# A change to a kernel

A Trainium2 kernel in raw Bass. Each change is traced through the code before it is run; then its result is given, and at the end why.

## The inputs

From the reference program:

~~~python
kernel_name = 'mk_lm_tower_d1_tok_ids1024_r4_df337a'
~~~

The reference program's inputs, by name, type and shape:

~~~text
x: int32 [8, 512]
L0_tok_weight: float32 [8000, 256]
L0_attn_w_aq: float32 [256, 8, 128]
L0_attn_w_ak: float32 [256, 8, 128]
L0_attn_w_av: float32 [256, 8, 128]
L0_attn_w_ao: float32 [8, 128, 256]
L0_ffn_Wr: float32 [256, 8]
L0_ffn_W1: float32 [8, 256, 1024]
L0_ffn_b1: float32 [8, 1024]
L0_ffn_W2: float32 [8, 1024, 256]
L0_ffn_b2: float32 [8, 256]
~~~

## The kernel

This version passes the check below. Parts that the changes do not touch are left out, as marked.

~~~python
import concourse.bass as bass
from concourse import mybir
from concourse.alu_op_type import AluOpType as ALU
from contextlib import ExitStack
F32 = mybir.dt.float32
F32R = mybir.dt.float32r
BF16 = mybir.dt.bfloat16
I32 = mybir.dt.int32
ACT = mybir.ActivationFunctionType
AX = mybir.AxisListType
P = 128
B, T, M = 8, 512, 256
H, D = 8, 128
VOCAB = 8000
N = B * T
TB = T // P
KT = M // P
NB = N // P
E, DI, TOPK = 8, 1024, 1024
EPS = 1e-5
ROWS = [(3, 0, 0, 0), (2, 1, 0, 512), (0, 1, 384, 896), (1, 0, 0, 1024)]
P_COL = {ib: col for ib, _, _, col in ROWS}
# ... lines 23 to 25 left out
T_FILLS = [([(2, 2), (2, 3), (3, 3)], 896), ([(0, 0), (0, 1), (0, 2), (0, 3)], 0),
           ([(1, 1), (1, 2), (1, 3)], 512)]
V_SLOT = {0: [0, 1], 1: [2], 2: [3], 3: [4], 4: [5], 5: [6], 6: [7], 7: []}
def build_attention(nc, a, ident, h2, x2, wr, shared):
    ctx = ExitStack()
    with ctx:
        def sb(name, shape, dt=F32):
            return ctx.enter_context(nc.sbuf_tensor(name, shape, dt))
# ... lines 34 to 39 left out
        neg_half = sb("neg_half", [P, TB])
# ... lines 41 to 50 left out
        xT = [sb(f"xT_{p}", [P, KT, T], F32R) for p in ("hi", "lo")]
# ... lines 52 to 74 left out
        def after(eng, name, count):
            if isinstance(count, int) and count <= 0:
                return
            eng.wait_ge(s[name], count)
# ... lines 79 to 92 left out
        def _(sp):
# ... lines 94 to 104 left out
            def store_h2(b):
                after(sp, "r_evac", b + 1)
                sp.dma_start(out_b[:, bass.ds(b * TB, TB), :], h2[:]).then_inc(s["h2_out"], 16)
# ... lines 108 to 124 left out
        def _(pool):
            nc.gpsimd.memset(neg_half[:], -0.5).then_inc(s["consts"], 1)
# ... lines 127 to 152 left out
            def norm(b, h, ks):
                alone(pool)
                for k in ks:
                    ib, _, _, col = ROWS[k]
                    pr = prob[:, h % 2, col:col + (ib + 1) * P]
                    nc.gpsimd.tensor_scalar(pr, pr, row_inv[:, h % 2, k:k + 1], 1.0,
                                            ALU.mult, ALU.mult).then_inc(s["norm_done"], 1)
            def add(b, h, x):
# ... lines 161 to 170 left out
                nc.gpsimd.tensor_tensor(cos[:], cos[:], sin[:], ALU.add).then_inc(s[f"{x}_add"], 1)
            def low(b, h, x):
                n = b * H + h
                cos, out = (q_cos, qT) if x == "q" else (k_cos, kT)
                after(pool, f"{x}_hi", n + 1)
                nc.gpsimd.tensor_tensor(out[1][:, h % 2, :], cos[:], out[0][:, h % 2, :].bitcast(F32),
                                        ALU.subtract).then_inc(s[f"{x}_lo"], 1)
# ... lines 178 to 206 left out
        def _(act):
            def hi_of(out, in_, name):
                nc.scalar.activation(out, in_, ACT.Copy).then_inc(s[name], 1)
# ... lines 210 to 216 left out
            def exp(b, h, k):
                n = b * H + h
                ib, bk, pc, col = ROWS[k]
# ... lines 220 to 222 left out
                nc.scalar.activation(pr, pr, ACT.Exp,
                                     bias=row_min[:, h % 2, k:k + 1], scale=-1.0,
                                     accum_out=row_sum[:, h % 2, k:k + 1]).then_inc(s["exp_done"], 1)
            def t_high(b, h, f):
                n = b * H + h
                pairs, col = T_FILLS[f]
# ... lines 229 to 294 left out
        def _(dve):
# ... lines 296 to 335 left out
            def t_low(b, h, f):
                n = b * H + h
                pairs, col = T_FILLS[f]
# ... lines 339 to 341 left out
            def minimum(b, h, k):
                n = b * H + h
                ib, bk, pc, col = ROWS[k]
                w = (ib + 1) * P
                nc.vector.tensor_tensor_reduce(prob[:, h % 2, col:col + w], s_ps[bk][:, pc:pc + w],
                                               mask_row[:, T - w:T], scale=-1.0 / D, scalar=3e38,
                                               op0=ALU.add, op1=ALU.min,
                                               accum_out=row_min[:, h % 2, k:k + 1])\
# ... lines 350 to 374 left out
            def normalise2(b, blocks):
# ... lines 376 to 378 left out
                for tb in blocks:
                    nc.vector.tensor_scalar(
                        x2[:, bass.ds(b * TB + tb, 1), :].rearrange("p o m -> p (o m)"),
                        h2[:, tb, :], mean_var2[:, tb, 0:1], rstd2[:, tb:tb + 1],
                        ALU.subtract, ALU.mult).then_inc(s["x2_ready"], 1)
# ... lines 384 to 460 left out
        def _(pe):
            PARTS = [(0, 0), (0, 1), (1, 0)]
# ... lines 463 to 490 left out
            def values(b, h, i):
# ... lines 492 to 494 left out
                products(proj_ps[i][:], [([t[:, kt, jb * P:(jb + 1) * P] for t in xT],
                                          [w[:, kt, g * 512:(g + 1) * 512] for w in w_qkv["v"]])
                                         for kt in range(KT)]).then_inc(s["v_proj"], 1)
            def scores(b, h, ks):
                n = b * H + h
                for k in ks:
                    ib, bk, pc, _ = ROWS[k]
# ... lines 502 to 506 left out
            def turn(b, h, f):
                n = b * H + h
                after(pe, "o_lo" if f == 1 else "t_lo", n if f == 1 else 3 * n + f // 2)
                for c, (jb, ib) in enumerate(T_FILLS[f][0]):
                    col = P_COL[ib] + jb * P
                    last = nc.tensor.transpose(t_ps[f][:, c * P:(c + 1) * P],
                                               prob[:, h % 2, col:col + P], ident[:])
# ... lines 514 to 591 left out
LIST_A = 32
CH = TOPK // P
HALF = 512
DT = DI // P
ROW = M + E
def build_middle(nc, a, ident, h2, x2, wr, score, score_rows, shared):
    ctx = ExitStack()
    with ctx:
        def sb(name, shape, dt=F32):
            return ctx.enter_context(nc.sbuf_tensor(name, shape, dt))
        def ps(name, shape=(P, 512)):
            return ctx.enter_context(nc.psum_tensor(name, list(shape), F32))
        NG = NB // TB
        EB = NB // 16
        top, total_e = sb("r_top", [P, NB]), sb("r_total", [P, NB])
        logit = sb("r_logit", [P, NB, E])
        stats, mean_var = sb("r_stats", [P, TB, 6]), sb("r_mean_var", [P, TB, 2])
        rstd, neg_half = sb("r_rstd", [P, TB]), sb("r_neg_half", [P, TB])
        groups_f, groups = sb("groups_f", [P, 2, P]), sb("groups", [P, 2, P], BF16)
        expert_i, expert_f = sb("expert_i", [P, E, P // E], I32), sb("expert_f", [P, P])
        own_i, own_f = sb("own_i", [P, 1], I32), sb("own_f", [P, 1])
        x2_flat = x2[:].rearrange("p b m -> p (b m)")
        taken = [0]
        def from_x2(size):
            taken[0] += size
            return x2_flat[:, taken[0] - size:taken[0]]
# ... lines 618 to 634 stand in the diff
        place_a, place_b = sb("place_a", [P, E, NB], I32), sb("place_b", [P, E, NB], I32)
        at_a, at_b = sb("at_a", [P, E, NB], BF16), sb("at_b", [P, E, NB], BF16)
        iota_i = sb("iota_i", [P, LIST_A], I32)
        iota32 = sb("iota32", [P, LIST_A], BF16)
        blk_i = sb("blk_i", [P, NB], I32)
        blk_no = sb("blk_no", [P, NB], BF16)
        tok_i = sb("tok_i", [P, 1], I32)
        tok_no = sb("tok_no", [P, 1])
        hot_a = sb("hot_a", [P, NB, LIST_A], BF16)
        hot_b = sb("hot_b", [P, NB, 3, LIST_A], BF16)
        list_tok = sb("list_tok", [LIST_A, LIST_A])
        list_f = sb("list_f", [LIST_A, LIST_A])
        tokens = [sb(f"tokens{e}", [P, CH], I32) for e in range(E)]
        raw1, raw2 = sb("raw1", [P, KT, DI]), sb("raw2", [P, DT, M])
        w1 = [[sb(f"w1_{i}{p}", [P, KT, DI], F32R) for p in ("hi", "lo")] for i in range(2)]
        w2 = [[sb(f"w2_{i}{p}", [P, DT, M], F32R) for p in ("hi", "lo")] for i in range(2)]
        b1_rows = sb("b1_rows", [E * DT, P])
        b1 = sb("b1", [P, E * DT])
        b1_e = [sb(f"b1_e{i}", [P, DT]) for i in range(2)]
        b2 = from_x2(E * M).rearrange("p (e m) -> p e m", m=M)
        got = [from_x2(CH * ROW).rearrange("p (c m) -> p c m", m=ROW) for i in range(2)]
        gate = [sb(f"gate{i}", [P, CH]) for i in range(2)]
        xT = [[sb(f"e_xT{i}{p}", [P, KT, TOPK], F32R) for p in ("hi", "lo")] for i in range(2)]
        hid = sb("hid", [P, 2, HALF])
        hT = [sb(f"hT_{p}", [P, 4, HALF], F32R) for p in ("hi", "lo")]
        y = [sb(f"y{i}", [P, TB, M]) for i in range(2)]
        up_ps = [ps("up0"), ps("up1")]
        y_ps = [[ps("y00"), ps("y01")], [ps("y10"), ps("y11")]]
        x_ps, l_ps = ps("x_ps"), ps("l_ps")
        r_xT = [y[i][:].rearrange("p (k t) m -> p k (t m)", k=KT) for i in range(2)]
        r_lT = [hid[0:E, i, :] for i in range(2)]
        r_x_ps = y_ps
# ... lines 667 to 673 stand in the diff
        block = ctx.enter_context(nc.Block())
        def after(eng, name, count):
            if isinstance(count, int) and count <= 0:
                return
            eng.wait_ge(s[name], count)
        def alone(eng):
            eng.sem_inc(s["e_apart"], 1)
        STEPS = 2 * DT
        RING = 4
        LAG = 2
        def experts(eng, body):
            for e in range(E):
                body(e, e % 2, e + 1 < E, e + 2 < E)
        def wide(x):
            return x.unsqueeze(2).to_broadcast([P, E, NB])
        @block.sync
        def _(sp):
            def load(e):
                after(sp, "w_lo2", 2 * e)
                sp.dma_start(raw1[:], a["w1"][e].rearrange("(t p) n -> p t n", p=P))\
                    .then_inc(s["raw_in"], 16)
                sp.dma_start(raw2[:], a["w2"][e].rearrange("(t p) m -> p t m", p=P))\
                    .then_inc(s["raw_in"], 16)
            sp.dma_start(groups_f[:], a["groups"][:, :, :]).then_inc(s["c_in"], 16)
            sp.dma_start(b1_rows[:], a["b1"].rearrange("e (t p) -> (e t) p", p=P))\
                .then_inc(s["c_in"], 16)
            load(0)
            sp.wait_ge(s["x2_ready"], NB)
            sp.dma_start(a["rows"].rearrange("(b p) m -> p b m", p=P)[:, NB - TB:NB, 0:M],
                         x2[:, NB - TB:NB, :]).then_inc(s["x2_out"], 16)
# ... lines 704 to 708 left out
            sp.dma_start(b2, a["b2"].rearrange("(o e) m -> o e m", o=1).to_broadcast([P, E, M]))\
                .then_inc(s["b2_in"], 16)
            experts(sp, lambda e, i, more, more2: load(e + 1) if more else None)
            for half in range(2):
                sp.wait_ge(s[f"added{half}"], 16 * TB * E)
        @block.gpsimd
        def _(pool):
            nc.gpsimd.memset(neg_half[:], -0.5).then_inc(s["r_const"], 1)
            nc.gpsimd.iota(expert_i[:], [[1, E], [0, P // E]], base=0, channel_multiplier=0)\
                .then_inc(s["c_const"], 1)
            nc.gpsimd.iota(tok_i[:], [[1, 1]], base=0, channel_multiplier=1)\
                .then_inc(s["c_const"], 1)
            pool.wait_ge(s["r_const"], 1)
            pool.wait_ge(s["r_aggr"], 1)
            nc.gpsimd.tensor_scalar(rstd[:], mean_var[:, :, 1], EPS, None, ALU.add)\
                .then_inc(s["r_eps"], 1)
            pool.wait_ge(s["r_eps"], 1)
            nc.gpsimd.tensor_tensor(rstd[:], rstd[:], neg_half[:], ALU.pow)\
                .then_inc(s["r_rstd"], 1)
            nc.gpsimd.iota(iota_i[:], [[1, LIST_A]], base=0, channel_multiplier=0)\
                .then_inc(s["c_const"], 1)
# ... lines 730 to 740 stand in the diff
                after(pool, "gate_ready", e - 1)
                alone(pool)
                for c in range(CH):
                    pool.indirect_dma_start(got[i][:, c, :], None, a["rows"][:, :],
                                            bass.IndirectOffsetOnAxis(tokens[e][:, c:c + 1], 0))\
                        .then_inc(s[f"rows_in{c // TB}{i}"], 16)
            def add(e, i, half):
# ... lines 748 to 751 left out
                for c in range(TB):
                    nc.gpsimd.tensor_scalar(y[half][:, c, :], y[half][:, c, :],
                                            gate[i][:, TB * half + c:TB * half + c + 1], 1.0,
                                            ALU.mult, ALU.mult).then_inc(s["y_gated"], 1)
# ... lines 756 to 758 left out
                for c in range(TB):
                    after(pool, "y_gated", TB * u + c + 1)
                    alone(pool)
                    pool.indirect_dma_start(a["out"][:, :],
                                            bass.IndirectOffsetOnAxis(
                                                tokens[e][:, TB * half + c:TB * half + c + 1], 0),
                                            y[half][:, c, :], None, compute_op=ALU.add)\
# ... lines 766 to 771 left out
            def body(e, i, more, more2):
                if e > 0:
                    add(e - 1, 1 - i, 1)
                if more2:
                    gather(e + 2, i)
                add(e, i, 0)
            experts(pool, body)
            add(E - 1, 1, 1)
        @block.vector
        def _(dve):
            step = [0]
            def chained(ins):
                step[0] += 1
                ins.then_inc(s["c_step"], 1)
                dve.wait_ge(s["c_step"], step[0])
# ... lines 787 to 792 left out
            def first_low(which, half):
                raw, w = ((raw1, w1), (raw2, w2))[which]
                n = (KT, DT)[which] // 2
                rows = slice(half * n, (half + 1) * n)
                dve.wait_ge(s["w_hi0"], 2 * which + half + 1)
                last = nc.vector.tensor_tensor(w[0][1][:, rows, :], raw[:, rows, :],
                                               w[0][0][:, rows, :].bitcast(F32), ALU.subtract)
                if half:
                    last.then_inc(s["w_lo2"], 1)
            for tb in range(TB):
                last = nc.vector.bn_stats(stats[:, tb, :], h2[:, tb, :])
            chained(last)
# ... lines 805 to 809 left out
            dve.wait_ge(s["r_rstd"], 1)
            for tb in range(TB):
                nc.vector.tensor_scalar(x2[:, NB - TB + tb, :], h2[:, tb, :], mean_var[:, tb, 0:1],
                                        rstd[:, tb:tb + 1], ALU.subtract, ALU.mult)\
                    .then_inc(s["x2_ready"], 1)
            for g in range(2, NG):
                copy_half(g)
                if g == 2:
                    dve.wait_ge(s["c_in"], 32)
                    dve.wait_ge(s["c_const"], 2)
                    nc.vector.tensor_scalar(own_i[:], tok_i[:], 4, None, ALU.logical_shift_right)
                    nc.vector.tensor_copy(tok_no[:], tok_i[:])
                    chained(nc.vector.tensor_copy(expert_f[:],
                                                  expert_i[:].rearrange("p e j -> p (e j)")))
                    chained(nc.vector.tensor_copy(own_f[:], own_i[:]))
                    chained(nc.vector.tensor_scalar(expert_f[:], expert_f[:], own_f[:, 0:1], None,
                                                    ALU.is_equal))
                    nc.vector.tensor_copy(groups[:, 0, :], expert_f[:])
                    nc.vector.tensor_tensor(groups[:, 1, :], expert_f[:], groups_f[:, 1, :], ALU.mult)\
                        .then_inc(s["c_groups"], 1)
                if g == 3:
# ... lines 831 to 837 stand in the diff
                    first_low((g - 4) // 2, g % 2)
            dve.wait_ge(s["r_logits_done"], NG)
            chained(nc.vector.tensor_reduce(top[:], r_l_ps, AX.X, ALU.max))
            nc.vector.tensor_tensor(logit[:], r_l_ps, top[:].unsqueeze(2).to_broadcast([P, NB, E]),
                                    ALU.subtract).then_inc(s["r_exp"], 1)
            dve.wait_ge(s["r_exp"], 2)
            chained(nc.vector.tensor_reduce(total_e[:], logit[:], AX.X, ALU.add))
            chained(nc.vector.reciprocal(total_e[:], total_e[:]))
            nc.vector.tensor_tensor(score[:].rearrange("p e b -> p b e"), logit[:],
                                    total_e[:].unsqueeze(2).to_broadcast([P, NB, E]), ALU.mult)\
                .then_inc(s["r_score"], 1)
            nc.vector.tensor_tensor(score_rows[:], logit[:],
                                    total_e[:].unsqueeze(2).to_broadcast([P, NB, E]), ALU.mult)\
# ... lines 851 to 861 stand in the diff
                                                       cand[:, k:k + 1].bitcast(F32), None,
# ... lines 863 to 912 stand in the diff
                wide_iota = iota32[:].unsqueeze(1).to_broadcast([P, NB, LIST_A])
                def spread(x):
                    return x[:, bass.ds(e, 1), :].rearrange("p o b -> p (o b)").unsqueeze(2)\
                        .to_broadcast([P, NB, LIST_A])
                nc.vector.tensor_tensor(hot_a[:], spread(at_a), wide_iota, ALU.is_equal)
                nc.vector.tensor_tensor(hot_b[:, :, 0, :], spread(at_b), wide_iota, ALU.is_equal)\
                    .then_inc(s["l_chain"], 1)
                dve.wait_ge(s["l_chain"], e * 3 + (chain0 + 1))
                nc.vector.tensor_scalar(hot_b[:, :, 1, :], hot_b[:, :, 0, :], tok_no[:, 0:1], None,
                                        ALU.mult)
                nc.vector.tensor_tensor(hot_b[:, :, 2, :], hot_b[:, :, 0, :],
                                        blk_no[:].unsqueeze(2).to_broadcast([P, NB, LIST_A]),
                                        ALU.mult).then_inc(s["hot_ready"], 1)
            def write_list(e, i):
                after(dve, "listed", e + 1)
                nc.vector.tensor_copy(list_tok[:], l_ps[0:LIST_A, 0:LIST_A]).then_inc(s["l_chain"], 1)
                dve.wait_ge(s["l_chain"], e * 3 + (chain0 + 2))
                nc.vector.scalar_tensor_tensor(list_f[:], l_ps[0:LIST_A, LIST_A:2 * LIST_A], float(P),
                                               list_tok[:], ALU.mult, ALU.add)\
                    .then_inc(s["l_chain"], 1)
                dve.wait_ge(s["l_chain"], e * 3 + (chain0 + 3))
                for q in range(P // LIST_A):
                    last = nc.vector.tensor_copy(
                        tokens[e][q * LIST_A:(q + 1) * LIST_A, :],
                        list_f[:].rearrange("a (c q) -> a q c", q=P // LIST_A)[:, q, :])
                last.then_inc(s["tok_ready"], 1)
            def low(out, in_, hi, name):
                nc.vector.tensor_tensor(out, in_, hi.bitcast(F32), ALU.subtract)\
                    .then_inc(s[name], 1)
            def split_weights(e, i, which):
                raw, w = ((raw1, w1), (raw2, w2))[which]
                after(dve, "w_hi2", 2 * (e - 1) + which + 1)
                low(w[i][1][:], raw[:], w[i][0][:], "w_lo2")
            def first_bias(e, i):
                after(dve, "b1_ready", e + 1)
                after(dve, "h_hi", STEPS * (e - 1))
                nc.vector.tensor_scalar(b1_e[i][:], b1[:, bass.ds(e * DT, DT)], 1.0, None, ALU.mult)\
                    .then_inc(s["b1_ready"], 1)
            def gates(e, i):
# ... lines 952 to 954 left out
                nc.vector.tensor_scalar(gate[i][:],
                                        got[i][:, :, bass.ds(e + M, 1)].rearrange("p c o -> p (c o)"),
                                        1.0, None, ALU.mult).then_inc(s["gate_ready"], 1)
            def xt_low(e, i, f):
                g, kt = divmod(f, 2)
                after(dve, "e_xt_hi", 4 * e + f + 1)
                cols = slice(g * HALF, (g + 1) * HALF)
                low(xT[i][1][:, kt, cols], x_ps[:], xT[i][0][:, kt, cols], "e_xt_lo")
            def results(e, half):
                u = 2 * e + half
                after(dve, "down_done", DT * (u + 1))
                dve.wait_ge(s["b2_in"], 16)
                after(dve, f"added{half}", 16 * TB * e)
                for k in range(2):
                    nc.vector.tensor_tensor(
                        y[half][:, 2 * k:2 * k + 2, :],
                        y_ps[half][k][:].rearrange("p (c m) -> p c m", m=M),
                        b2[:, bass.ds(e, 1), :].to_broadcast([P, 2, M]), ALU.add)\
                        .then_inc(s["y_b2"], 1)
            one_hots(0)
            write_list(0, 0)
            first_bias(0, 0)
            one_hots(1)
            write_list(1, 1)
            for f in range(2):
                xt_low(0, 0, f)
            def body(e, i, more, more2):
                for t in range(STEPS):
# ... lines 983 to 992 left out
                    low(hT[1][:, t % RING, :], hid[:, t % 2, :],
                        hT[0][:, t % RING, :], "h_lo")
                    if t == LAG and not (isinstance(e, int) and e == 0):
                        results(e - 1, 1)
                    if t == DT + LAG:
                        results(e, 0)
                    if more2:
                        if t == 0:
                            one_hots(e + 2)
                        if t == 5:
                            write_list(e + 2, i)
                    if more:
                        if t == 5:
                            first_bias(e + 1, 1 - i)
                        if t in (6, 8):
                            split_weights(e + 1, 1 - i, (t - 6) // 2)
            experts(dve, body)
            results(E - 1, 1)
        @block.scalar
        def _(act):
            def hi_of(out, in_, name):
                nc.scalar.activation(out, in_, ACT.Copy).then_inc(s[name], 1)
            def split_weights(e, i, which):
                raw, w = ((raw1, w1), (raw2, w2))[which]
                after(act, "raw_in", 32 * (e + 1))
                after(act, "down_done", STEPS * (e - 1))
                hi_of(w[i][0][:], raw[:], "w_hi2")
            def xt_high(e, i, f):
                g, kt = divmod(f, 2)
                after(act, "e_xt_tr", 4 * e + f + 1)
                after(act, "up_done", STEPS * (e - 1))
                hi_of(xT[i][0][:, kt, g * HALF:(g + 1) * HALF], x_ps[:], "e_xt_hi")
            def first_high(which, half):
                raw, w = ((raw1, w1), (raw2, w2))[which]
                n = (KT, DT)[which] // 2
                rows = slice(half * n, (half + 1) * n)
                act.wait_ge(s["raw_in"], 32)
                hi_of(w[0][0][:, rows, :], raw[:, rows, :], "w_hi0")
            for g in range(NG + 1):
                if g < NG:
# ... lines 1033 to 1035 left out
                    nc.scalar.activation(r_xT[g % 2][:, 0, :], r_x_ps[g % 2][0][:], ACT.Copy)\
                        .then_inc(s["r_copy0"], 1)
                if g >= 1:
# ... lines 1039 to 1042 left out
                    nc.scalar.activation(r_lT[u % 2], r_lT_ps[u % 2], ACT.Copy)\
                        .then_inc(s["r_lT"], 1)
                if 3 <= g < 7:
                    first_high((g - 3) // 2, (g - 3) % 2)
            act.wait_ge(s["r_exp"], 1)
            nc.scalar.activation(logit[:], logit[:], ACT.Exp).then_inc(s["r_exp"], 1)
            for f in range(2):
                xt_high(0, 0, f)
            def body(e, i, more, more2):
                after(act, "b1_ready", e + 2)
                for t in range(STEPS):
                    k = e * STEPS + t
# ... lines 1055 to 1061 left out
                    nc.scalar.activation(hid[:, t % 2, :], up_ps[t % 2][:], ACT.Gelu, bias=bias)
                    after(act, "down_done", k - (RING - 1))
                    nc.scalar.activation(hT[0][:, t % RING, :], up_ps[t % 2][:], ACT.Gelu,
# ... lines 1065 to 1070 left out
        def _(pe):
            PARTS = [(0, 0), (0, 1), (1, 0)]
            def turn_score():
                for c in range(2):
                    last = nc.tensor.transpose(x_ps[:, c * P:(c + 1) * P],
                                               score[:].rearrange("p e (b c) -> p c (e b)", c=2)[:, c, :],
                                               ident[:])
                last.then_inc(s["turned"], 1)
            def total(which, n):
                return nc.tensor.matmul(l_ps[:, 0:n], groups[:, which, :], count_bf[:, 0:n],
                                        start=True, stop=True)
            pe.wait_ge(s["wr_in"], 16)
            for g in range(NG + 2):
                if g < NG:
                    pe.wait_ge(s["x2_ready"], TB * (g + 1))
                    for kt in range(KT):
                        if g >= 2:
                            pe.wait_ge(s[f"r_copy{kt}"], g - 1)
                        for tb in range(TB):
                            last = nc.tensor.transpose(r_x_ps[g % 2][kt][:, tb * P:(tb + 1) * P],
                                                       x2[:, TB * g + tb, kt * P:(kt + 1) * P],
                                                       ident[:])
                        last.then_inc(s["r_tr"], 1)
                if 1 <= g <= NG:
# ... lines 1095 to 1097 left out
                    for kt in range(KT):
                        pe.wait_ge(s[f"r_copy{kt}"], u + 1)
                        last = nc.tensor.matmul(r_lT_ps[u % 2], wr[:, kt, :], r_xT[u % 2][:, kt, :],
                                                start=kt == 0, stop=kt == KT - 1)
                    last.then_inc(s["r_logitsT"], 1)
                if g >= 2:
                    u = g - 2
                    pe.wait_ge(s["r_lT"], u + 1)
                    for tb in range(TB):
                        last = nc.tensor.transpose(r_l_ps[:, TB * u + tb, :],
                                                   r_lT[u % 2][:, tb * P:(tb + 1) * P],
                                                   ident[0:E, 0:E])
                    last.then_inc(s["r_logits_done"], 1)
                if g == 3:
                    pe.wait_ge(s["c_in"], 32)
                    nc.tensor.transpose(x_ps[:, 0:E * DT], b1_rows[:], ident[0:E * DT, 0:E * DT])\
                        .then_inc(s["b1_tr"], 1)
            pe.wait_ge(s["b1_ready"], 1)
            pe.wait_ge(s["r_score"], 1)
            turn_score()
            pe.wait_ge(s["c_groups"], 1)
            for r in range(ITERATIONS):
# ... lines 1120 to 1130 stand in the diff
            def write_list(e):
                after(pe, "hot_ready", e + 1)
                after(pe, "tok_ready", e)
                for t in range(NB):
                    last = nc.tensor.matmul(l_ps[0:LIST_A, 0:2 * LIST_A], hot_a[:, t, :],
                                            hot_b[:, t, 1:3, :].rearrange("p k b -> p (k b)"),
                                            start=t == 0, stop=t == NB - 1)
                last.then_inc(s["listed"], 1)
            def turn(e, i, f):
                g, kt = divmod(f, 2)
                after(pe, f"rows_in{g}{i}", 16 * TB * (e // 2 + 1))
                after(pe, "e_xt_lo", 4 * e + f)
                for c in range(TB):
                    last = nc.tensor.transpose(x_ps[:, c * P:(c + 1) * P],
                                               got[i][:, TB * g + c, kt * P:(kt + 1) * P], ident[:])
                last.then_inc(s["e_xt_tr"], 1)
            def up(e, i, t):
                k = e * STEPS + t
                half, dt = divmod(t, DT)
                after(pe, "h_hi", k - 1)
                todo = [(w1[i][x][:, kt, dt * P:(dt + 1) * P],
                         xT[i][z][:, kt, half * HALF:(half + 1) * HALF])
                        for kt in range(KT) for x, z in PARTS]
                for c, (l, r) in enumerate(todo):
                    last = nc.tensor.matmul(up_ps[t % 2][:], l, r, start=c == 0,
                                            stop=c == len(todo) - 1)
                last.then_inc(s["up_done"], 1)
            def down(e, i, t):
                k = e * STEPS + t
                half, dt = divmod(t, DT)
# ... lines 1161 to 1163 left out
                for c in range(TB):
                    for n, (x, z) in enumerate(PARTS):
                        last = nc.tensor.matmul(
                            y_ps[half][c // 2][:, (c % 2) * M:(c % 2 + 1) * M],
                            hT[x][:, t % RING, c * P:(c + 1) * P], w2[i][z][:, dt, :],
                            start=dt == 0 and c % 2 == 0 and n == 0,
                            stop=dt == DT - 1 and c % 2 == 1 and n == 2)
                last.then_inc(s["down_done"], 1)
            write_list(0)
            write_list(1)
            for f in range(2):
                turn(0, 0, f)
            def body(e, i, more, more2):
                for t in range(STEPS):
                    if t == 0:
                        after(pe, "e_xt_lo", 4 * e + 2)
                        after(pe, "w_lo2", 2 * e + 2)
                    if t == DT:
                        after(pe, "e_xt_lo", 4 * e + 4)
                    up(e, i, t)
                    if t >= LAG:
                        down(e, i, t - LAG)
                    elif not (isinstance(e, int) and e == 0):
                        down(e - 1, 1 - i, STEPS + t - LAG)
                    if more2 and t == 2:
                        write_list(e + 2)
                    if more and 11 <= t < 15:
                        turn(e + 1, 1 - i, t - 11)
                    if isinstance(e, int) and e == 0 and t in (2, 3):
                        turn(0, 0, t)
            experts(pe, body)
            for t in range(LAG):
                down(E - 1, 1, STEPS + t - LAG)
def build(nc, a):
    ctx = ExitStack()
    with ctx:
        def sb(name, shape):
            return ctx.enter_context(nc.sbuf_tensor(name, shape, F32))
        score, score_rows = sb("score", [P, E, NB]), sb("score_rows", [P, NB, E])
# ... lines 1203 to 1205 left out
        with (nc.sbuf_tensor("x2", [P, NB, M], F32) as x2, nc.sbuf_tensor("h2", [P, TB, M], F32) as h2,
              nc.sbuf_tensor("wr", [P, KT, E], F32) as wr):
            build_attention(nc, a, ident, h2, x2, wr, shared)
            build_middle(nc, a, ident, h2, x2, wr, score, score_rows, shared)
def kernel(x, L0_tok_weight, L0_attn_w_aq, L0_attn_w_ak, L0_attn_w_av, L0_attn_w_ao,
# ... lines 1211 to 1221 left out
    same = i[None, :] // NB == i[:, None] // NB
    arrays = {
# ... lines 1224 to 1227 left out
        "wr": L0_ffn_Wr, "w1": L0_ffn_W1, "b1": L0_ffn_b1, "w2": L0_ffn_W2, "b2": L0_ffn_b2,
        "rope": rope.astype(np.float32), "ident": np.eye(P, dtype=np.float32),
        "mask": np.where(later, np.float32(1e30), np.float32(0)),
        "groups": np.stack([same, same & later], 1).astype(np.float32),
# ... lines 1232 to 1241 left out
~~~

## The check

Each version is built for the chip and then run in the instruction-level simulator with its race detector on. The run must end, and the outputs must be finite and agree with the reference within bounds. A version can fail by a data race, a semaphore race, a deadlock, NaN or inf, wrong values, a read of memory that it has not written, or a refusal by the build. The simulator fills memory that was never written with NaN and refuses most reads of bytes that still belong to an earlier tile.

## Change 1, to the kernel above

~~~diff
--- before.py
+++ after.py
@@ -618,17 +618,22 @@
         scoreT = sb("scoreT", [P, 2 * P])
         least = sb("least", [P, 1], I32)
         ITERATIONS = 15
-        step_bits = sb("step_bits", [P, ITERATIONS, 3], I32)
+        FUSED = 11
         cand = sb("cand", [P, 3], I32)
+        back = sb("back", [P, ITERATIONS, 3], I32)
+        base3 = sb("base3", [P, 3], I32)
+        high = sb("high", [P, 1], I32)
+        low_cand = sb("low_cand", [P, 3], I32)
+        step_bits = sb("step_bits", [P, 2, 3], I32)
         hits = sb("hits", [P, 3, 2 * P], BF16)
         count_bf = sb("count_bf", [P, 3], BF16)
+        gelu_first = sb("gelu_first", [P, 1])
         enough = sb("enough", [P, 3])
         steps = sb("steps", [P, 1])
-        steps_i = sb("steps_i", [P, 1], I32)
         above, equal = from_x2(2 * P), from_x2(2 * P)
+        before_a, before_e = from_x2(2 * P), from_x2(2 * P)
         chosen = from_x2(2 * P)
-        need = sb("need", [P, 1])
-        base = sb("base", [P, 1])
+        need = sb("need", [P, 2])
         rank = sb("rank", [P, 2, P])
         all_ones = sb("all_ones", [P, 2 * P])
         place = sb("place", [P, E, NB], I32)
@@ -667,7 +672,7 @@
         r_lT_ps = [up_ps[i][0:E, :] for i in range(2)]
         r_l_ps = l_ps[:, 0:NB * E].rearrange("p (b e) -> p b e", e=E)
         names = """r_tr r_copy0 r_copy1 r_logitsT r_lT r_logits_done r_step r_exp r_score r_const r_aggr r_eps
-            r_rstd c_in b2_in c_const c_step c_groups s_step counted totalled marked ranked turned b1_tr b1_ready
+            r_rstd c_in b2_in c_const c_step c_groups s_step counted totalled marked ranked turned b1_tr b1_ready hot_a0 hot_b00 hot_b01
             w_hi0 raw_in w_hi2 w_lo2 up_done down_done h_hi h_lo e_xt_tr e_xt_hi e_xt_lo hot_ready listed
             tok_ready rows_in00 rows_in01 rows_in10 rows_in11 gate_ready y_b2 y_gated added0 added1 l_chain e_apart""".split()
         s = {n: ctx.enter_context(nc.semaphore(n)) for n in names} | shared
@@ -730,11 +735,15 @@
             nc.gpsimd.iota(blk_i[:], [[1, NB]], base=0, channel_multiplier=0)\
                 .then_inc(s["c_const"], 1)
             nc.gpsimd.memset(all_ones[:], 1.0).then_inc(s["c_const"], 1)
-            nc.gpsimd.memset(least[:], 0).then_inc(s["c_const"], 1)
-            for r in range(ITERATIONS):
-                for k in range(3):
-                    nc.gpsimd.memset(step_bits[:, r, k:k + 1], (k + 1) << (28 - 2 * r))\
+            for k in range(3):
+                nc.gpsimd.memset(cand[:, k:k + 1], (k + 1) << 28).then_inc(s["c_const"], 1)
+                for z in range(2):
+                    nc.gpsimd.memset(step_bits[:, z, k:k + 1], (k + 1) << (4 - 2 * z))\
                         .then_inc(s["c_const"], 1)
+                for r in range(ITERATIONS):
+                    nc.gpsimd.memset(back[:, r, k:k + 1],
+                                     -(k + 1) << (28 - 2 * r) if r in (FUSED, ITERATIONS - 1)
+                                     else -3 * (k + 1) << (26 - 2 * r)).then_inc(s["c_const"], 1)
             def gather(e, i):
                 after(pool, "tok_ready", e + 1)
                 after(pool, "e_xt_tr", 4 * (e - 1))
@@ -831,7 +840,7 @@
                     dve.wait_ge(s["b1_tr"], 1)
                     nc.vector.tensor_copy(b1[:], x_ps[:, 0:E * DT]).then_inc(s["b1_ready"], 1)
                 if g == 4:
-                    dve.wait_ge(s["c_const"], 6 + 3 * ITERATIONS)
+                    dve.wait_ge(s["c_const"], 5 + 3 * (3 + ITERATIONS))
                     nc.vector.tensor_copy(iota32[:], iota_i[:])
                     chained(nc.vector.tensor_copy(blk_no[:], blk_i[:]))
                 if g >= 4:
@@ -851,11 +860,14 @@
                 .then_inc(s["r_score"], 1)
             dve.wait_ge(s["turned"], 1)
             nc.vector.tensor_copy(scoreT[:], x_ps[:, 0:2 * P]).then_inc(s["s_step"], 1)
+            at = [1]
+            def search_step(ins):
+                at[0] += 1
+                ins.then_inc(s["s_step"], 1)
+            thrice = steps[:].to_broadcast([P, 3])
             for r in range(ITERATIONS):
-                dve.wait_ge(s["s_step"], 4 * r + 1)
-                nc.vector.tensor_tensor(cand[:], step_bits[:, r, :], least[:].to_broadcast([P, 3]),
-                                        ALU.bitwise_or).then_inc(s["s_step"], 1)
-                dve.wait_ge(s["s_step"], 4 * r + 2)
+                delta = float(1 << (28 - 2 * r))
+                dve.wait_ge(s["s_step"], at[0])
                 with nc.allow_low_precision(reason="counts up to 256 are exact in bfloat16"):
                     for k in range(3):
                         last = nc.vector.tensor_scalar(hits[:, k, :], scoreT[:],
@@ -863,50 +875,74 @@
                                                        ALU.is_ge, ALU.add,
                                                        accum_out=count_bf[:, k:k + 1])
                 last.then_inc(s["counted"], 1)
+                if r < FUSED:
+                    search_step(nc.vector.tensor_tensor(base3[:], cand[:], back[:, r, :], ALU.add))
+                elif r != FUSED + 1:
+                    before = cand if r == FUSED else low_cand
+                    search_step(nc.vector.tensor_tensor(base3[:], before[:], back[:, r, :], ALU.add))
                 dve.wait_ge(s["totalled"], r + 1)
-                nc.vector.tensor_scalar(enough[:], l_ps[:, 0:3], float(TOPK), None, ALU.is_ge, ALU.add,
-                                        accum_out=steps[:]).then_inc(s["s_step"], 1)
-                dve.wait_ge(s["s_step"], 4 * r + 3)
-                nc.vector.tensor_scalar(steps_i[:], steps[:], float(1 << (28 - 2 * r)), None, ALU.mult)\
-                    .then_inc(s["s_step"], 1)
-                dve.wait_ge(s["s_step"], 4 * r + 4)
-                nc.vector.tensor_tensor(least[:], least[:], steps_i[:], ALU.bitwise_or)\
-                    .then_inc(s["s_step"], 1)
-            dve.wait_ge(s["s_step"], 4 * ITERATIONS + 1)
+                search_step(nc.vector.tensor_scalar(enough[:], l_ps[:, 0:3], float(TOPK), None,
+                                                    ALU.is_ge, ALU.add, accum_out=steps[:]))
+                dve.wait_ge(s["s_step"], at[0])
+                if r < FUSED:
+                    search_step(nc.vector.scalar_tensor_tensor(cand[:], thrice, delta, base3[:],
+                                                               ALU.mult, ALU.add))
+                elif r == FUSED:
+                    search_step(nc.vector.scalar_tensor_tensor(high[:], steps[:], delta, base3[:, 0:1],
+                                                               ALU.mult, ALU.add))
+                    dve.wait_ge(s["s_step"], at[0])
+                    search_step(nc.vector.tensor_tensor(cand[:], step_bits[:, 0, :],
+                                                        high[:].to_broadcast([P, 3]), ALU.bitwise_or))
+                elif r < ITERATIONS - 1:
+                    rest = step_bits[:, 1, :] if r == FUSED + 1 else base3[:]
+                    search_step(nc.vector.scalar_tensor_tensor(low_cand[:], thrice, delta, rest,
+                                                               ALU.mult, ALU.add))
+                    dve.wait_ge(s["s_step"], at[0])
+                    search_step(nc.vector.tensor_tensor(cand[:], low_cand[:],
+                                                        high[:].to_broadcast([P, 3]), ALU.bitwise_or))
+                else:
+                    search_step(nc.vector.scalar_tensor_tensor(low_cand[:, 0:1], steps[:], delta,
+                                                               base3[:, 0:1], ALU.mult, ALU.add))
+                    dve.wait_ge(s["s_step"], at[0])
+                    search_step(nc.vector.tensor_tensor(least[:], low_cand[:, 0:1], high[:],
+                                                        ALU.bitwise_or))
+            dve.wait_ge(s["s_step"], at[0])
             dve.wait_ge(s["x2_out"], 16 * B)
-            def mark(out, op):
+            def mark(out, op, k):
                 with nc.allow_low_precision(reason="counts up to 256 are exact in bfloat16"):
                     return nc.vector.tensor_scalar(out, scoreT[:], least[:, 0:1].bitcast(F32), None,
-                                                   op, ALU.add, accum_out=count_bf[:, 0:1])
-            def ranks(marks, k):
-                dve.wait_ge(s["ranked"], k)
-                chained(nc.vector.tensor_copy(base[:], l_ps[:, 0:1]))
-                chained(nc.vector.tensor_tensor_scan(rank[:].rearrange("p c t -> p (c t)"), all_ones[:],
-                                                     marks, base[:, 0:1], ALU.mult, ALU.add))
-            flat_rank = rank[:].rearrange("p c t -> p (c t)")
-            mark(above, ALU.is_gt).then_inc(s["counted"], 1)
-            dve.wait_ge(s["totalled"], ITERATIONS + 1)
-            chained(nc.vector.tensor_scalar(need[:], l_ps[:, 0:1], -1.0, float(TOPK),
+                                                   op, ALU.add, accum_out=count_bf[:, k:k + 1])
+            def prefix(out, marks):
+                return nc.vector.tensor_tensor_scan(out, all_ones[:], marks, 0.0, ALU.mult, ALU.add)
+            mark(above, ALU.is_gt, 0)
+            mark(equal, ALU.is_equal, 1).then_inc(s["counted"], 1)
+            dve.wait_ge(s["counted"], ITERATIONS + 1)
+            prefix(before_a, above)
+            chained(prefix(before_e, equal))
+            nc.vector.scalar_tensor_tensor(before_a, above, -4.0 * TOPK, before_a, ALU.mult, ALU.add)
+            dve.wait_ge(s["ranked"], 1)
+            chained(nc.vector.tensor_scalar(need[:], l_ps[:, 4:6], -1.0, float(TOPK),
                                             ALU.mult, ALU.add))
-            mark(equal, ALU.is_equal).then_inc(s["marked"], 1)
-            ranks(equal, 1)
-            chained(nc.vector.scalar_tensor_tensor(chosen, flat_rank, need[:, 0:1], equal,
-                                                   ALU.is_le, ALU.mult))
-            chained(nc.vector.tensor_tensor(chosen, chosen, above, ALU.add))
-            with nc.allow_low_precision(reason="counts up to 256 are exact in bfloat16"):
-                nc.vector.tensor_reduce(count_bf[:, 0:1], chosen, AX.X, ALU.add)\
-                    .then_inc(s["marked"], 1)
-            ranks(chosen, 2)
-            nc.vector.scalar_tensor_tensor(flat_rank, chosen, -4.0 * TOPK, flat_rank,
-                                           ALU.mult, ALU.add).then_inc(s["marked"], 1)
+            nc.vector.scalar_tensor_tensor(chosen, before_e, need[:, 0:1], equal, ALU.is_le, ALU.mult)
+            chained(nc.vector.tensor_scalar(before_e, before_e, need[:, 0:1], need[:, 1:2],
+                                            ALU.min, ALU.subtract))
+            chained(nc.vector.scalar_tensor_tensor(before_a, chosen, -4.0 * TOPK, before_a,
+                                                   ALU.mult, ALU.add))
+            nc.vector.tensor_tensor(rank[:].rearrange("p c t -> p (c t)"), before_a, before_e, ALU.add)\
+                .then_inc(s["marked"], 1)
+            def places(e0, e1):
+                chained(nc.vector.tensor_scalar(
+                    place[:, e0:e1, :].rearrange("p e (b c) -> p c e b", c=2),
+                    x_ps[:, 0:E * NB].rearrange("p (c e b) -> p c e b", c=2, e=E)[:, :, e0:e1, :],
+                    5.0 * TOPK - 1.0, None, ALU.add))
+                nc.vector.tensor_scalar(place_a[:, e0:e1, :], place[:, e0:e1, :], 5, None,
+                                        ALU.logical_shift_right)
+                chained(nc.vector.tensor_scalar(place_b[:, e0:e1, :], place[:, e0:e1, :], LIST_A - 1,
+                                                None, ALU.bitwise_and))
+                nc.vector.tensor_copy(at_b[:, e0:e1, :], place_b[:, e0:e1, :])
+                chained(nc.vector.tensor_copy(at_a[:, e0:e1, :], place_a[:, e0:e1, :]))
             dve.wait_ge(s["turned"], 2)
-            chained(nc.vector.tensor_scalar(place[:].rearrange("p e (b c) -> p c e b", c=2),
-                                            x_ps[:, 0:E * NB].rearrange("p (c e b) -> p c e b", c=2, e=E),
-                                            4.0 * TOPK - 1.0, None, ALU.add))
-            chained(nc.vector.tensor_scalar(place_a[:], place[:], 5, None, ALU.logical_shift_right))
-            chained(nc.vector.tensor_scalar(place_b[:], place[:], LIST_A - 1, None, ALU.bitwise_and))
-            nc.vector.tensor_copy(at_a[:], place_a[:])
-            chained(nc.vector.tensor_copy(at_b[:], place_b[:]))
+            places(0, 1)
             chain0 = 0
             def one_hots(e):
                 after(dve, "listed", e)
@@ -1120,11 +1156,12 @@
                 pe.wait_ge(s["counted"], r + 1)
                 total(0, 3).then_inc(s["totalled"], 1)
             pe.wait_ge(s["counted"], ITERATIONS + 1)
-            total(0, 1).then_inc(s["totalled"], 1)
-            for k in range(2):
-                pe.wait_ge(s["marked"], k + 1)
-                total(1, 1).then_inc(s["ranked"], 1)
-            pe.wait_ge(s["marked"], 3)
+            for k, terms in enumerate([((0, 0), (1, 1)), ((1, 0), (1, 1))]):
+                for n, (which, col) in enumerate(terms):
+                    last = nc.tensor.matmul(l_ps[:, 4 + k:5 + k], groups[:, which, :],
+                                            count_bf[:, col:col + 1], start=n == 0, stop=n == 1)
+            last.then_inc(s["ranked"], 1)
+            pe.wait_ge(s["marked"], 1)
             for c in range(2):
                 last = nc.tensor.transpose(x_ps[:, c * P:(c + 1) * P], rank[:, c, :], ident[:])
             last.then_inc(s["turned"], 1)
~~~

### Trace

1. Inventory, in diff order.
- Buffers: `step_bits` shrinks to [P,2,3]. New: `back`, `base3`, `high`, `low_cand`, `gelu_first`, and `before_a`, `before_e` from x2. `need` becomes [P,2]. `steps_i` and `base` go.
- Semaphore names `hot_a0 hot_b00 hot_b01` are added.
- Pool: memsets of `cand`, `step_bits`, `back`, incrementing `c_const`. The `least` memset goes.
- Vector: the `c_const` wait, the search loop on `s_step`, `counted` and `totalled`, then marking and ranking through `l_ps[:, 4:6]`, `ranked` and `marked`. Place work moves into `places(e0, e1)`, called as `places(0, 1)`.
- PE: two two-term groups into columns 4 and 5 of `l_ps`, and one `marked` wait.

2. x2 carving. x2 has 32*256 = 8192 floats per partition. Taken: above and equal 512, before_a and before_e 512, chosen 256, b2 8*256 = 2048, got 2*8*264 = 4224. The sum is 7552, which fits. The new scratch is at 512 to 1023, written after `dve.wait_ge(s["x2_out"], 16 * B)` and after the router has consumed x2. The b2 load's wait is among the lines left out, but b2 begins at 1280, past all this scratch. No overlap.

3. `c_const`. Pool increments: expert_i, tok_i, iota_i, blk_i and all_ones give 5. Each k adds 1 for cand, 2 for step_bits and 15 for back, so 54 in all. The total is 59. The wait is `5 + 3 * (3 + ITERATIONS)` = 59, so every constant has landed before the search. The last r evaluates `-(k + 1) << 0`; the arm with `26 - 2 * r` = -2 is not evaluated.

4. Is the search arithmetic exact in fp32?
- r=0: cand is (k+1)<<28 and back is -3(k+1)<<26, so base3 is (k+1)<<26. The next cand is steps*2^28 + base3, the correct refinement.
- r=10 leaves granule 2^6 with values below 2^30, so 24 bits suffice.
- r=11: back is -(k+1)<<6, leaving the settled prefix. high = prefix + steps*64, and cand = high | (k+1)<<4.
- r=12: low_cand = steps*16 + (k+1)<<2, ORed with high.
- r=13: back is -3(k+1), giving low + (k+1), then steps*4 is added.
- r=14: back is -(k+1), and least = low | high.
The Trainium skill's DVE scalar-operand page gives fp32 arithmetic with exact bitwise operations; this split keeps both exact.

5. Search ordering. `at[0]` starts at 1 with the scoreT copy. At r=0, base3 makes it 2, enough/steps makes it 3, wait 3, cand makes it 4, and r=1 waits 4. At r=11 the values run base3, steps, wait, high, wait, cand. At r=12 no base3 is issued, and step_bits[:,1] is a constant. At r=14 least is followed by `dve.wait_ge(s["s_step"], at[0])`. Each consumer therefore waits for its producer. `high` is first written at r=11 and first read after that, and `low_cand` at r=12 before r=13. `least` no longer needs a memset because it is fully written at r=14.

6. PE handshake. `counted` r+1 precedes matmul r, and DVE reads l_ps after `totalled` r+1. The next matmul waits for a count issued after that read has been waited on. `counted` 16 is raised by the equal mark; PE waits for it and raises `ranked` once, on the second group. DVE waits 1. `marked` is raised once and waited on once. No stranded wait appears.

7. Two accumulation groups in one bank: does the second start spoil the first? Column 4's group receives both terms before column 5's start. The Trainium skill's PSUM page says `first_mm` clears bits and not data, so column 4's finished sum remains. Both groups take columns 0 and 1 of count_bf, written by the marks. Sound.

8. Ranking chain. The prefixes wait for both marks through `counted`. The unchained write of before_a is followed by the chained `need`, whose wait covers the earlier in-order vector operation. chosen and before_e end in a chained wait, then before_a is chained before rank reads it. Algebra: need0 = K - above total - equal before; need1 = K - above before - equal before. min(before_e, need0) - need1 plus before_a is the global rank minus K. With 5K-1 added and 4K subtracted for members, this is rank-1, which matches the old form. Operands are SBUF, except `need` and the place read, which take one PSUM tensor each on the vector engine.

9. Places. `places(0, 1)` writes place, place_a, place_b, at_a and at_b only at `[:, 0:1, :]`. The old code wrote `[:]`, all eight experts. Who writes slices 1 to 7? The diff defines `places` and prints one call. After it come `chain0 = 0` and `def one_hots(e):`. The later vector sequence is printed and unchanged: `one_hots(0)`, `write_list(0, 0)`, `first_bias(0, 0)`, `one_hots(1)`. The lines left out are untouched by the diff, so they cannot call a name the diff introduces. The printed loop body calls `one_hots(e + 2)` at t == 0 with no places call before it.

10. First consequence. `one_hots(0)` reads slice 0, which is valid. `one_hots(1)` runs `nc.vector.tensor_tensor(hot_a[:], spread(at_a), wide_iota, ALU.is_equal)` with spread taking `x[:, bass.ds(1, 1), :]`: 32 bf16 per partition that nothing in this phase wrote under that name. The bytes are either NaN fill or leftovers of the attention phase's freed buffers. at_b has the same hole. No semaphore repairs this, since no producer exists. If such a read were tolerated, NaN compares false and expert 1's token list would be zeros or garbage, a wrong output.

11. Remaining additions. The three `hot_*` semaphores and gelu_first have no printed use and are harmless. The small SBUF additions (back 180 bytes, the rest tens of bytes) are minor, and the full sum cannot be formed.

12. Weighing. The search, its waits and the ranking hold up. The certain fault on every schedule is the read of at_a and at_b slice 1 with no writer, met at `one_hots(1)` before any output of expert 1. An unwritten read is the expected first report; wrong values are the alternative if leftover bytes go unflagged.

Verdict before the run: it reads memory that it has not written, or goes out of bounds (chance of passing: 3 in 100).

### Result

The version read memory that it had not written, or went out of bounds.

~~~text
RuntimeError: Attempt to read data for sbuf tensor at_a (id: 84) accessed memory that's potentially conflicting with
  - wq_lo (line 33, 
~~~

## Trying a fix

Step 9 found it: `at_a` in the message (id 84) is the buffer of which `places(0, 1)` fills slice 0 alone, and the list is cut after `wq_lo`, an attention buffer. The repair needs `places(1, E)` before `one_hots(1)` and before expert 0's `tok_ready` lets PE reuse `x_ps`.

~~~diff
--- before.py
+++ after.py
@@ -1009,4 +1009,5 @@
                         .then_inc(s["y_b2"], 1)
             one_hots(0)
+            places(1, E)
             write_list(0, 0)
             first_bias(0, 0)
~~~

The added call fills slices 1 to 7 of `place`, `place_a`, `place_b`, `at_a` and `at_b` before any later expert reads them, while expert 0's one-hots still go first. Its read of `x_ps` is waited for before `tok_ready` 1, on which the gather and then `turn(0, 0, 0)` depend. `chained` keeps its own count, so no other wait shifts. The remaining risk is a wrong value or race hidden after the first fault; the traced arithmetic speaks against it. Chance of passing: 90 in 100.

The patched version passed the check.

The run confirms that the added call cures the fault: slices 1 to 7 now have a producer, and the search and ranking pass with it. It was not run on a chip. Expert 0's token list now queues behind `places(1, E)` on the vector engine, while its one-hots keep their lead. Calling `places(0, E)` in place of `places(0, 1)` would also supply the slices, but would drop the split.

## Why change 1 failed

The rule is the stated check: the simulator refuses most reads of bytes that still belong to an earlier tile, as those of `at_a` slice 1 did here. Before the change, `nc.vector.tensor_copy(at_a[:], place_a[:])` and its twin for `at_b` filled all eight expert slices at once.

A chip would be harmed too (not run): by the code, the one-hots of experts 1 to 7 would come from stale bytes, so their token lists, gathered rows and scattered results would be wrong.

The trace in hindsight. The forecast was right, and by the real cause. Steps 9 and 10 decided it. The recount agrees: 59 on `c_const`, 7552 floats of x2, 32 bf16 per slice, 180 bytes for `back`. Step 10 left open "NaN fill or leftovers"; the message points to leftovers. It also settles step 12's alternative of wrong values, since the read was flagged first. Step 9 rested partly on left-out lines, soundly: unchanged lines cannot call a function that the diff introduces. Step 2 left the wait of the b2 load unseen. The patched version keeps the search and ranking of steps 4 to 8 as the change wrote them, and it passed.

To carry over. When a change turns a whole-tensor write into a function over a range of slices, list every call and its range, and check that each slice that later code reads is written by a call that comes before the read.
